# A change to a kernel

A Trainium2 kernel in Tile. Each change is traced through the code before it is run; then its result is given, and at the end why.

## The inputs

From the reference program:

~~~python
kernel_name = 'mk_adj_preln_d2_adj_256_fd6e89'
def setup_inputs(seed: int = 0):
    np.random.seed(seed)
    _w = jnp.asarray
    def _rec_inputs():
        import jax
        import jax.numpy as jnp
        _gk = jax.random.key(seed)
        x = -0.0002928 + 1 * jax.random.normal(jax.random.fold_in(_gk, 1), (16, 1024, 256), jnp.float32)
        _a = jax.random.bernoulli(jax.random.fold_in(_gk, 2), 0.0078125, (1024, 1024))
        _a = jnp.logical_or(_a, jnp.swapaxes(_a, -1, -2))
        _a = jnp.logical_or(_a, jnp.eye(1024, dtype=bool))
        _af = _a.astype(jnp.float32)
        _af = _af * jax.random.uniform(jax.random.fold_in(_gk, 3), (1024, 1024), jnp.float32, 0.05, 5.06092)
        adj = _af
        return x, adj
    x, adj = _rec_inputs()
    def _L0_gnn_setup():
        import jax, jax.numpy as jnp
        import numpy as np
        HEADS = 4
        key = jax.random.key(seed)
        k1, k2, k3 = jax.random.split(key, 3)
        B, N, C = (16, 1024, 256)
        x = jax.random.normal(k1, (B, N, C), dtype=jnp.float32)
        para = jnp.ones((1, C, 32, 32), dtype=jnp.float32)
        adj = jax.random.normal(k2, (N, N), dtype=jnp.float32)
        kv_w = jax.random.normal(k3, (C, 2 * C), dtype=jnp.float32) * 0.02
        return {'x': x, 'para': para, 'adj': adj, 'kv_w': kv_w}
    _L0_gnn_all = _L0_gnn_setup()
    _L0_gnn_in = {k: v for k, v in _L0_gnn_all.items() if k in ('para', 'kv_w', )}
    del _L0_gnn_all
    def _L1_gnn_setup():
        import jax, jax.numpy as jnp
        import numpy as np
        EPS = 1e-05
        def _batchnorm(x, gamma, beta):
            mu = jnp.mean(x, axis=0)
            var = jnp.var(x, axis=0)
            return (x - mu) * jax.lax.rsqrt(var + EPS) * gamma + beta
        key = jax.random.key(seed)
        ks = jax.random.split(key, 4)
        b, n, d, h, o = (32, 2048, 256, 512, 256)
        features = jax.random.normal(ks[0], (b, n, d), dtype=jnp.float32)
        A = jax.random.uniform(ks[1], (n, n), dtype=jnp.float32)
        lim1 = float(np.sqrt(6.0 / (d + h)))
        W1 = jax.random.uniform(ks[2], (h, d), minval=-lim1, maxval=lim1, dtype=jnp.float32)
        b1 = jnp.zeros((h,), jnp.float32)
        lim2 = float(np.sqrt(6.0 / (h + o)))
        W2 = jax.random.uniform(ks[3], (o, h), minval=-lim2, maxval=lim2, dtype=jnp.float32)
        b2 = jnp.zeros((o,), jnp.float32)
        g1 = jnp.ones((h,), jnp.float32)
        be1 = jnp.zeros((h,), jnp.float32)
        g2 = jnp.ones((o,), jnp.float32)
        be2 = jnp.zeros((o,), jnp.float32)
        return {'features': features, 'A': A, 'W1': W1, 'b1': b1, 'g1': g1, 'be1': be1, 'W2': W2, 'b2': b2, 'g2': g2, 'be2': be2}
    _L1_gnn_all = _L1_gnn_setup()
    _L1_gnn_in = {k: v for k, v in _L1_gnn_all.items() if k in ('W1', 'b1', 'g1', 'be1', 'W2', 'b2', 'g2', 'be2', )}
    del _L1_gnn_all
    return {
        "x": x,
        "adj": adj,
        "L0_gnn_para": _L0_gnn_in["para"],
        "L0_gnn_kv_w": _L0_gnn_in["kv_w"],
        "L1_gnn_W1": _L1_gnn_in["W1"],
        "L1_gnn_b1": _L1_gnn_in["b1"],
        "L1_gnn_g1": _L1_gnn_in["g1"],
        "L1_gnn_be1": _L1_gnn_in["be1"],
        "L1_gnn_W2": _L1_gnn_in["W2"],
        "L1_gnn_b2": _L1_gnn_in["b2"],
        "L1_gnn_g2": _L1_gnn_in["g2"],
        "L1_gnn_be2": _L1_gnn_in["be2"],
    }
~~~

## The kernel

This version passes the check below. Parts that the changes do not touch are left out, as marked.

~~~python
import math
from contextlib import ExitStack
import concourse.bass as bass
import concourse.tile as tile
from concourse import mybir
from concourse.bass import ts
from concourse.masks import make_identity
from concourse._compat import with_exitstack
F32 = mybir.dt.float32
AF = mybir.ActivationFunctionType
ALU = mybir.AluOpType
AX = mybir.AxisListType
PSUM = bass.MemoryType.PSUM
DRAM = bass.MemoryType.DRAM
P = 128
# ... lines 16 to 22 left out
def fast_path(
# ... lines 24 to 26 left out
    adj: bass.AP,
# ... lines 28 to 39 left out
):
    nc = tc.nc
    B, N, C = x.shape
    HD = C // HEADS
    F1 = W1.shape[0]
    NC = N // P
    CC = C // P
    FC = F1 // P
    NH = N // 512
    TT = B * N // 512
    SCALE = (1.0 + 1e-06) / (math.sqrt(HD) + 1e-06)
    const = ctx.enter_context(tc.tile_pool(name="fconst", bufs=1))
    dram = ctx.enter_context(tc.tile_pool(name="fdram", bufs=1, space=DRAM))
    x1_d = [dram.tile([N, C], F32, tag=f"fx1_{b}", name=f"fx1_{b}") for b in range(B)]
    row_d = [dram.tile([N], F32, tag=f"frow_{b}", name=f"frow_{b}") for b in range(B)]
    hT_d = [dram.tile([CC, P, N], F32, tag=f"fhT_{b}", name=f"fhT_{b}") for b in range(B)]
# ... lines 56 to 61 stand in the diff
    z1_d = [dram.tile([P, FC, 512], F32, tag=f"fz1_{t}", name=f"fz1_{t}") for t in range(TT)]
    ident = const.tile([P, P], F32, tag="ident", name="f_ident")
    make_identity(nc, ident)
    ones = const.tile([P, 32], F32, tag="ones", name="f_ones")
    nc.vector.memset(ones, 1.0)
    mhalf = const.tile([P, NC], F32, tag="mhalf", name="f_mhalf")
    nc.vector.memset(mhalf, -0.5)
    def column(src, n, name):
        t = const.tile([P, n], F32, tag=name, name=f"f_{name}")
        nc.gpsimd.dma_start(t, src.rearrange("(f p) -> p f", p=P))
        return t
    b1_t, g1_t, be1_t = column(b1, FC, "b1"), column(g1, FC, "g1"), column(be1, FC, "be1")
    b2_t, g2_t, be2_t = column(b2, CC, "b2"), column(g2, CC, "g2"), column(be2, CC, "be2")
    lasting = ctx.enter_context(tc.tile_pool(name="flasting", bufs=1))
    LASTING = ["z"] * 4 + [None] * 2 + ["w2n", "w2T"]
# ... lines 77 to 81 left out
    class BatchNorm:
# ... lines 83 to 105 left out
        def affine(self, f0, f1):
            at = slice(f0, f1)
            nc.vector.tensor_mul(self.s[:, at], self.rstd[:, at], self.gamma[:, at])
            if self.offset is not None:
                for f in range(f0, f1):
                    one = slice(f, f + 1)
                    nc.vector.scalar_tensor_tensor(
# ... lines 113 to 117 left out
                        ALU.add,
# ... lines 119 to 142 left out
    ps_o = ctx.enter_context(tc.tile_pool(name="fps_o", bufs=1, space=PSUM))
    ps_t = ctx.enter_context(tc.tile_pool(name="fps_t", bufs=1, space=PSUM))
    with ExitStack() as stage:
        ps_s = stage.enter_context(tc.tile_pool(name="fps_s", bufs=3, space=PSUM))
        big = stage.enter_context(tc.tile_pool(name="fbig", bufs=1))
        two = stage.enter_context(tc.tile_pool(name="ftwo", bufs=2))
        w4 = stage.enter_context(tc.tile_pool(name="fw4", bufs=5))
        pp = stage.enter_context(tc.tile_pool(name="fpp", bufs=NC))
        ow = stage.enter_context(tc.tile_pool(name="fow", bufs=1))
        small = stage.enter_context(tc.tile_pool(name="fsmall", bufs=2))
        st1 = big.tile([P, FC, TT, 6], F32, tag="st1", name="f_st1")
        bn1.st = st1
        def load_x(b, step=NC):
            xt = big.tile([P, NC, C], F32, tag="x", name=f"f_x_{b}")
            from_x = x[b].rearrange("(c p) d -> p c d", p=P)
            for c in range(0, NC, step):
                nc.sync.dma_start(xt[:, c : c + step, :], from_x[:, c : c + step, :])
            return xt
        xs, xr = {0: load_x(0, 2)}, {}
        adj_t = []
        for c in range(NC):
            if LASTING[c] is None:
                t = big.tile([P, N], F32, tag=f"adj{c}", name=f"f_adj_{c}")
# ... lines 166 to 169 left out
            nc.sync.dma_start(t, adj[ts(c, P), :])
            adj_t.append(t)
        kvw_t = big.tile([P, CC, 2 * C], F32, tag="kvw", name="f_kvw")
        nc.sync.dma_start(kvw_t, kv_w.rearrange("(c p) d -> p c d", p=P))
        para_v = para.rearrange("o (c p) h w -> p (o c) (h w)", p=P)
        class Norm:
# ... lines 176 to 198 left out
            def vector_scale(self, c0, c1):
# ... lines 200 to 203 left out
                nc.vector.tensor_reduce(
                    self.sums[:, c0:c1], self.h[:, c0:c1, :], AX.X, ALU.add
# ... lines 206 to 247 left out
        def prepare_end(b):
            norms[b].relu(0, NC)
            hs[b] = norms.pop(b).h
        def prepare_row(b):
            cols[b] = small.tile([P, NC], F32, tag="col", name=f"f_col_{b}")
            nc.vector.tensor_scalar_mul(cols[b], sums_of[b], -0.5 / C)
            row = big.tile([P, N], F32, tag="row", name=f"f_row_{b}")
            rows[b] = row
            if b > 0:
                nc.sync.dma_start(row_d[b].rearrange("(c p) -> p c", p=P), sums_of[b])
                nc.sync.dma_start(row, row_d[b].unsqueeze(0).to_broadcast([P, N]))
                return
            ps = ps_s.tile([P, NC, P], F32, tag="s", name=f"f_rps_{b}")
            for c in range(NC):
                nc.tensor.transpose(
                    ps[:, c, :], sums_of[b][:, c : c + 1].to_broadcast([P, P]), ident
                )
            first = ps.rearrange("p c q -> p (c q)")
            second = ps_s.tile([P, NC, P], F32, tag="s", name="f_rps2_0")
            for c in range(NC):
                nc.tensor.transpose(
                    second[:, c, :], sums_of[0][:, c : c + 1].to_broadcast([P, P]), ident
                )
            w = w4.tile([P, N], F32, tag="w4", name="f_w_0_0")
            for g in range(NH):
                at = slice(512 * g, 512 * (g + 1))
                nc.scalar.activation(
                    w[:, at], first[:, at], AF.Abs, bias=cols[0][:, 0:1], scale=0.5 / C
                )
                nc.scalar.activation(w[:, at], w[:, at], AF.Tanh)
            nc.vector.tensor_copy(row, second.rearrange("p c q -> p (c q)"))
            for g in range(NH):
                at = slice(512 * g, 512 * (g + 1))
                nc.vector.scalar_tensor_tensor(
                    w[:, at], w[:, at], 1.0, adj_t[0][:, at], ALU.subtract, ALU.mult
                )
            ws[0, 0] = w
        def weights(b, c):
            differences(b, c)
            masked(b, c)
# ... lines 288 to 295 left out
        def masked_aside(b, c):
# ... lines 297 to 300 left out
            nc.gpsimd.tensor_mul(w, w, adj_t[c])
        def masked(b, c):
            w = ws[b, c]
            nc.vector.scalar_tensor_tensor(w, w, 1.0, adj_t[c], ALU.subtract, ALU.mult)
        hTs = {}
        def turn_h(b):
            hTs[b] = []
            for d, queue in enumerate((nc.sync, nc.gpsimd)):
                t = pp.tile([P, 4, NC, 32], F32, tag="acc", name=f"f_hQ_{b}_{d}", bufs=2)
# ... lines 310 to 313 left out
                to = pp.tile([P, N], F32, tag="p", name=f"f_hT_{b}_{d}")
                for a in range(4):
                    for k in range(4):
                        queue.dma_start(
                            to[ts(k, 32), ts(a, 32 * NC)],
                            t[ts(a, 32), k].rearrange("i c r -> i (c r)"),
                        )
                hTs[b].append(to)
        class Seven:
            def __init__(self, b, name, n, c, turned, part, kt, sums):
                self.b, self.name, self.n, self.c = b, name, n, c
                self.turned, self.part, self.kt, self.all_sums, self.ps = turned, part, kt, sums, {}
                score, o = (ps_s, "s"), (ps_o, "o")
                self.banks = {
                    "x": score,
                    2: (ps_t, "t"),
# ... lines 330 to 367 left out
            def copy(self, i, j):
                nc.scalar.copy(self.c(i, j), self.ps["x"])
            def add(self, i, j, m):
                nc.vector.tensor_add(self.c(i, j), self.c(i, j), self.ps[m])
        def h_sums(b, hT):
            t23 = ow.tile([P, 2, 512], F32, tag="sums", name=f"f_kt23_{b}")
            kt4 = pp.tile([P, 2, 512], F32, tag="acc", name=f"f_kt4_{b}", bufs=2)[:, 0]
# ... lines 375 to 382 left out
        def projections(b, kT, v, part, kt, sums):
# ... lines 384 to 386 left out
            K = Seven(b, "k", 0, lambda i, j: kT[:, i, ts(j, 512)], False, part, kt, sums)
            return V, K
        def graph(b, between):
            gps = [ps_s.tile([P, N], F32, tag="s", name=f"f_gps_{b}_{d}") for d in range(CC)]
            hT = None
            para_t = []
            for c in range(NC):
                for step in between.get(c, ()):
                    step()
                if c == 5:
                    for d in range(CC):
                        t = w4.tile([P, N], F32, tag="w4", name=f"f_para_{b}_{d}")
                        nc.sync.dma_start(t, para_v[:, d, :])
                        para_t.append(t)
                w = ws.pop((b, c))
# ... lines 402 to 412 left out
                if c == 0:
                    hT = hTs.pop(b)
                if b == 0 and c == NC - 2:
                    part, kt = h_sums(b, hT)
            for step in between.get(NC, ()):
                step()
            kT = big.tile([P, CC, N], F32, tag="kT", name=f"f_kT_{b}")
            qT = big.tile([P, CC, N], F32, tag="qT", name=f"f_qT_{b}")
            v = big.tile([P, NC, C], F32, tag="v", name=f"f_v_{b}")
            def queries(d):
                nc.vector.tensor_mul(qT[:, d, :], gps[d], para_t[d])
                nc.scalar.activation(qT[:, d, :], qT[:, d, :], AF.Relu, scale=-SCALE)
            for step in between.get("late", ()):
                step()
            if b == 0:
                V, K = projections(b, kT, v, part, kt, key_sums[0])
                V.product(1)
                V.copy(0, 0)
                for d in range(CC):
# ... lines 432 to 437 stand in the diff
                V.copy(1, 0)
                V.product(7)
                K.product(2)
                K.add(0, 0, 2)
                V.product(5)
# ... lines 443 to 448 stand in the diff
                V.add(1, 0, 4)
                V.product(3)
                V.copy(0, 1)
                K.product(5)
                K.copy(1, 1)
                K.product(7)
                K.add(1, 0, 7)
                K.add(1, 1, 7)
                K.product(4)
                K.add(1, 0, 4)
                for d in range(CC):
                    nc.scalar.activation(qT[:, d, :], qT[:, d, :], AF.Relu, scale=-SCALE)
                K.product(3)
                K.copy(0, 1)
                return qT, kT, v
            for d in range(CC):
                ps = ps_s.tile([P, N], F32, tag="s", name=f"f_kps_{b}_{d}")
# ... lines 466 to 474 left out
                nc.scalar.copy(kT[:, d, :], ps)
                queries(d)
            for step in values(b, hT, v):
                step()
            return qT, kT, v
        def values(b, hT, v):
            copies = []
            for c4 in range(0, NC, 4):
                ps = ps_s.tile([P, 4, C], F32, tag="s", name=f"f_vps_{b}_{c4}")
# ... lines 484 to 492 left out
                copies.append(
# ... lines 494 to 502 left out
        def pair_sums(b, n0, n1):
            n = n1 - n0
            a = h_pairs(b, n0, n1)
            t = pp.tile([P, 4, 2, P], F32, tag="p", name=f"f_gs_{b}_{n0}")
# ... lines 507 to 514 left out
        def turn_h_aside(b):
            for d in range(CC):
                t = pp.tile([P, 4, NC, 32], F32, tag="p", name=f"f_hQ_{b}_{d}")
# ... lines 518 to 521 left out
                to = hT_d[b][d].rearrange("(k i) n -> i k n", k=4)
                for a in range(4):
                    nc.gpsimd.dma_start(
                        to[:, :, ts(a, 32 * NC)],
                        t[ts(a, 32)].rearrange("i k c r -> i k (c r)"),
                    )
        def graph_seven(b, left, norm, load_more, last):
            gps = {
                d: ps_s.tile([P, N], F32, tag="s", name=f"f_gps_{b}_{d}") for d in reversed(range(CC))
            }
            add0, collect, invert, spread, scale, add1 = left
            w5th = pp.tile([P, N], F32, tag="acc", name=f"f_w_{b}_5", bufs=2)
            rest = pp.tile([P, 2, 4, P], F32, tag="acc", name=f"f_gsr_{b}", bufs=2)
            sums_h = ow.tile([P, 4, 2, P], F32, tag="oT", name=f"f_gs_{b}", bufs=2)
            later = [pp.tile([P, N], F32, tag="p", name=f"f_w_{b}_{c}") for c in (6, 7)]
# ... lines 537 to 540 left out
            for d in range(CC):
                t = pp.tile([P, N], F32, tag="p", name=f"f_hT_{b}_{d}")
                nc.sync.dma_start(t, hT_d[b][d])
                hT.append(t)
            qT = big.tile([P, CC, N], F32, tag="qT", name=f"f_qT_{b}")
            nc.sync.dma_start(qT, para_v)
            load_more(0, 2)
            kT = big.tile([P, CC, N], F32, tag="kT", name=f"f_kT_{b}")
            v = big.tile([P, NC, C], F32, tag="v", name=f"f_v_{b}")
            room = kT.rearrange("p d (h k) -> p (d h) k", h=2)
# ... lines 551 to 570 left out
            x = ps_t.tile([P, 512], F32, tag="t", name=f"f_gpsx_{b}")
            m7 = ps_o.tile([P, 512], F32, tag="o", name=f"f_gps7_{b}")
# ... lines 573 to 606 left out
            sums = big.tile([P, 2, 4, P], F32, tag="row", name=f"f_kvs_{b}")
# ... lines 608 to 658 left out
            for c in range(NC):
                ws.pop((b, c))
            def relu_queries(d):
                nc.scalar.activation(qT[:, d, :], qT[:, d, :], AF.Relu, scale=-SCALE)
            V, K = projections(b, kT, v, part, kt, sums)
# ... lines 664 to 667 left out
            V.add(0, 0, 2)
            for d in range(CC):
                nc.vector.tensor_mul(qT[:, d, :], both(d), qT[:, d, :])
# ... lines 671 to 683 left out
            V.add(1, 0, 7)
            V.add(1, 1, 7)
# ... lines 686 to 688 left out
            V.add(1, 0, 4)
# ... lines 690 to 693 left out
            if last:
                K.add(0, 0, 2)
# ... lines 696 to 707 left out
            else:
                norm.relu(0, 4, False)
                K.add(0, 0, 2)
# ... lines 711 to 718 left out
            def late():
                K.add(1, 0, 7)
                K.add(1, 1, 7)
                K.add(1, 0, 4)
# ... lines 723 to 728 left out
            return (qT, kT, v), todo
        def attention(b, qT, kT, v, hooks, aside, behind):
            steps = [(g, pair) for g in range(NH) for pair in range(HEADS // 2)]
            p_of, acc_of, odd_of, oT_of, o_of, red_of = {}, {}, {}, {}, {}, {}
            def scores(s, within=None, before_last=(), after_last=()):
                g, pair = steps[s]
                for m in range(NC):
                    ps = ps_s.tile([P, 2, 512], F32, tag="s", name=f"f_s_{b}_{s}_{m}")
                    for e in range(2):
                        rows_e = slice(e * HD, (e + 1) * HD)
                        nc.tensor.matmul(
                            ps[:, e, :],
                            kT[rows_e, pair, ts(m, P)],
                            qT[rows_e, pair, ts(g, 512)],
# ... lines 743 to 745 left out
                    p = pp.tile([P, 2, 512], F32, tag="p", name=f"f_p_{b}_{s}_{m}")
                    nc.scalar.activation(p, ps, AF.Exp)
                    p_of[s, m] = p
                    if m == 1:
                        acc = pp.tile(
# ... lines 751 to 754 left out
                    elif m == 3:
                        odd = ow.tile([P, 2, 16, 32], F32, tag="sums", name=f"f_sums_{b}_{s}")
# ... lines 757 to 759 left out
                    elif m > 3:
                        to = flat if m % 2 else acc_of[s]
                        nc.vector.tensor_add(to, to, p)
                    if m == 5 and within:
                        within()
                for step in before_last:
                    step()
                nc.vector.tensor_add(acc_of[s], acc_of[s], flat)
                for step in after_last:
                    step()
            def partial(s):
                g, pair = steps[s]
                t = odd_of.pop(s)
                nc.vector.transpose(
                    t.rearrange("p e j i -> p (e j i)"),
                    acc_of.pop(s).rearrange("p e q -> p (e q)"),
# ... lines 776 to 780 left out
                nc.vector.tensor_reduce(red_of[g][:, pair], t, AX.X, ALU.add)
            def values(s):
                g, pair = steps[s]
                o_of[s] = ps_o.tile([P, 512], F32, tag="o", name=f"f_o_{b}_{s}")
                for m in range(NC):
                    p = p_of.pop((s, m))
# ... lines 787 to 794 left out
                if pair == 0:
                    oT_of[g] = ow.tile(
                        [P, HEADS // 2, 4, 4, 32], F32, tag="oT", name=f"f_oT_{b}_{g}", bufs=2
                    )
                nc.vector.transpose(
                    oT_of[g][:, pair].rearrange("p j c i -> p c j i"),
                    o_of.pop(s).rearrange("p (c j i) -> p c j i", c=4, j=4),
                )
            def finish(g):
                kept = {}
                def collect():
                    t = ow.tile([32, RECS, 4], F32, tag="parts", name=f"f_parts_{b}_{g}")
                    red = red_of.pop(g).rearrange("p h e j -> p (h e j)")
# ... lines 808 to 810 left out
                def invert():
                    t = small.tile([32, HEADS // 2, 2, 16], F32, tag="rec", name=f"f_rec_{b}_{g}")
                    every = t.rearrange("p h e j -> p (h e j)")
                    nc.vector.tensor_reduce(every, kept["parts"], AX.X, ALU.add)
# ... lines 815 to 826 left out
                def scale():
                    oT = oT_of.pop(g)
                    blocks = oT.rearrange("p h j c i -> p (h j c) i")
# ... lines 830 to 837 left out
                    t = ow.tile(
                        [P, HEADS // 2, 4, 4, 32],
                        F32,
                        tag="att",
                        name=f"f_att_{b}_{g}",
                    )
                    for a in range(4):
                        for j in range(4):
                            queue = nc.sync if a < 2 else nc.gpsimd
                            queue.dma_start(
                                t[ts(j, 32), :, a].rearrange("r h c i -> r h (c i)"),
                                oT[ts(a, 32), :, j].rearrange("r h c i -> r h (c i)"),
                            )
                    kept["att"] = t
                def add():
                    here = xr[b][:, 4 * g : 4 * g + 4, :].rearrange("p c (h i) -> p c h i", i=32)
                    nc.vector.tensor_add(
                        here, here, kept["att"].rearrange("p h a c i -> p c (h a) i")
                    )
                return [collect, invert, spread, scale, add]
            first = finish(0)
            collect, invert, spread, scale, add = first
            for i in range(len(steps)):
                scores(
                    i,
                    collect if i == 2 else None,
                    [
                        *hooks.get(i, ()),
# ... lines 866 to 875 left out
            return [add] + finish(1)
        KH = NC // 2
        def block(k, j):
            return ahatT[:, KH * k : KH * (k + 1), ts(j, 512)]
        def third_tiles(b, k):
            return [
                pp.tile([P, 2, 512], F32, tag="p", name=f"f_t{k}_{b}_{i}") for i in range(KH // 2)
# ... lines 883 to 905 left out
        def sums_of_h(b, h1):
            def pair_of_sums(n):
                return pp.tile([P, 2, KH, P], F32, tag="acc", name=f"f_hs{n}_{b}", bufs=2)
# ... lines 909 to 916 left out
        def linear1(b, h1, thirds, between, made=None):
# ... lines 918 to 930 left out
            def new(n):
                return ps_s.tile([P, 512], F32, tag="s", name=f"f_aps{n}_{b}")
# ... lines 933 to 936 left out
            if b + 2 == B:
                spare = big.tile([P, 4, 512], F32, tag="v", name="f_u")
            else:
                spare = [
                    t[:, i]
                    for t in (
                        ow.tile([P, 2, 512], F32, tag="oT", name=f"f_u{n}_{b}", bufs=2)
# ... lines 944 to 960 left out
            between[0]()
# ... lines 962 to 964 left out
            between[1]()
# ... lines 966 to 973 left out
            between[2](agg, spare[:, 0:2] if b + 2 == B else None)
        FH = FC // 2
# ... lines 976 to 985 left out
        def make_key_sums():
            t = pp.tile([P, 8, P], F32, tag="acc", name="f_kvs", bufs=2)
# ... lines 988 to 995 left out
            key_sums.append(t.rearrange("p (m n) q -> p m n q", m=2))
        key_sums = []
        def load_w1_sums(b):
            t = pp.tile([P, 4, FH * P], F32, tag="p", name=f"f_w1s_{b}")
            nc.sync.dma_start(t, w1s_d)
            return t
        def linear1_seven(b, agg, sums, up, middle, between_adds, ending):
            t23 = pp.tile([P, 2, 512], F32, tag="p", name=f"f_zt23_{b}")
            t4 = pp.tile([P, 2, 512], F32, tag="acc", name=f"f_zt4_{b}", bufs=2)
# ... lines 1005 to 1021 left out
            def new(n):
                return ps_s.tile([P, FH, 512], F32, tag="s", name=f"f_zps{n}_{b}")
# ... lines 1024 to 1035 left out
            def add_biased(i, j, ps):
                for n in range(FH):
                    f = FH * i + n
                    nc.vector.scalar_tensor_tensor(
                        c[i, j][:, n, :], ps[n], b1_t[:, f : f + 1], up[:, n, :], ALU.add, ALU.add
# ... lines 1041 to 1069 left out
            m3 = [
                ps_t.tile([P, 512], F32, tag="t", name=f"f_zps3a_{b}"),
                ps_o.tile([P, 512], F32, tag="o", name=f"f_zps3b_{b}"),
# ... lines 1073 to 1079 left out
        def linear1_out(b, g, aggT, parts=range(0, FC, 2)):
            t = NH * b + g
            for f2 in parts:
                ps = ps_s.tile([P, 2, 512], F32, tag="s", name=f"f_zps_{t}_{f2}")
# ... lines 1084 to 1113 left out
        ):
            sums = []
            def first():
                early()
                if b + 1 < B:
                    sums.append(load_w1_sums(b))
            def second(agg, up):
                turning()
                if up is None:
                    up = ow.tile([P, 2, 512], F32, tag="oT", name=f"f_u4_{b}", bufs=2)
# ... lines 1124 to 1137 left out
            linear1(
                b, h1, thirds, [first, late, second if b + 1 < B else very_last], made
            )
        def leave(b):
            nc.sync.dma_start(x1_d[b].rearrange("(c p) d -> p c d", p=P), xr[b])
        def again(b):
            xr[b] = load_x(b)
        def arrive(b):
            if b < B:
                xs[b] = load_x(b)
        ahatT = big.tile([P, NC, N], F32, tag="ahatT", name="f_ahatT")
        ROW = P // NC
        def columns(i):
            view = ahatT.rearrange("p m (i q) -> p m i q", i=NC)
            return view[:, :, :, ROW * i : ROW * (i + 1)]
        def as_columns(nodes):
            return nodes.rearrange("p (q i) -> p i q", i=NC)
        deg = small.tile([P, NC], F32, tag="deg", name="f_deg", bufs=1)
        rsum = small.tile([P, NC], F32, tag="rsum", name="f_rsum", bufs=1)
# ... lines 1157 to 1182 stand in the diff
            nc.scalar.activation(
                unused(f"r{m}"), adj_t[m], AF.Copy, accum_out=rsum[:, m : m + 1]
            )
        def column_sums(m):
            nc.scalar.activation(
                ahatT[:, m, :], ahatT[:, m, :], AF.Copy, accum_out=deg[:, m : m + 1]
            )
        def diagonal():
            on = unused("d").rearrange("p (m q) -> p m q", q=P)
            for m in range(NC):
# ... lines 1193 to 1199 stand in the diff
            nc.gpsimd.tensor_tensor(dinv, deg, mhalf, ALU.pow)
        def roots_row():
            t = pp.tile([P, N], F32, tag="p", name="f_drow")
            ps = ps_s.tile([P, NC, P], F32, tag="s", name="f_drowps")
            for c in range(NC):
                nc.tensor.transpose(ps[:, c, :], dinv[:, c : c + 1].to_broadcast([P, P]), ident)
            nc.scalar.copy(
                t.rearrange("p (i c q) -> p c i q", i=NC, c=NC),
                ps.rearrange("p c (q i) -> p c i q", i=NC),
            )
            drow.append(t)
        def scale_adj(m):
            nc.vector.scalar_tensor_tensor(
                ahatT[:, m, :], ahatT[:, m, :], dinv[:, m : m + 1], drow[0], ALU.mult, ALU.mult
            )
# ... lines 1215 to 1220 left out
        def turn_weights(src, to, out, n):
            k = N // (n * P)
            t = to.rearrange("p (k q n r) -> p k q n r", k=k, q=4, n=n)
# ... lines 1224 to 1231 left out
                )
        with tc.manual_schedule(engines={ENG.PE, ENG.Activation, ENG.DVE, ENG.Pool, ENG.SP}):
            BY_VECTOR = 6
            HALF = NC // 2
            sums_of[0] = small.tile([P, NC], F32, tag="sums", name="f_sums_0")
            norm = Norm(xs[0], "a0", sums_of[0])
            norm.stats(0, HALF)
            norm.invert(0, HALF)
            norm.stats(HALF, BY_VECTOR)
            norm.shifts(0, HALF)
            norm.stats(BY_VECTOR, NC)
            norm.invert(HALF, NC)
            norm.vector_relu(BY_VECTOR, NC)
            norm.relu(0, HALF, False)
            norm.shifts(HALF, NC)
# ... lines 1247 to 1259 stand in the diff
            def load_w1T():
                nc.sync.dma_start(w1T, w1T_d)
            qkv = graph(
# ... lines 1263 to 1309 stand in the diff
                    if b == 0:
                        for c in range(2):
                            hooks.setdefault(c, []).append(lambda c=c: weights(b + 1, c))
                    else:
                        for i, c in enumerate((0, 2, 3, 4)):
                            hooks.setdefault(i, []).append(lambda c=c: differences(b + 1, c))
                            aside[i] = [lambda c=c: masked_aside(b + 1, c)]
                        aside[1].append(lambda: differences(b + 1, 1))
# ... lines 1318 to 1324 stand in the diff
                else:
                    hooks[0] = [lambda norm=norm: norm.relu(0, NC, False)]
                    w2T = lasting.tile([P, FC, C], F32, tag="w2T", name="f_w2T")
                    nc.sync.dma_start(w2T, w2T_d)
                left = attention(b, *qkv, hooks, aside, behind)
                def more(c):
                    return lambda: weights(b + 1, c)
                norm = Norm(xr[b], f"b{b}")
                between = {
                    0: [
                        lambda: turn_h(b + 1), more(2), left[0], left[1], left[2], more(3),
                        left[3], left[4], more(4),
                    ],
                    1: [more(5)],
                    2: [more(6), lambda: norm.stats(0, 4)],
# ... lines 1340 to 1345 left out
                if b == 0:
                    scale = [lambda m=m: scale_adj(m) for m in range(NC)]
                    between[3].insert(0, roots_row)
                    between[4] = scale[:3] + between[4] + [scale[3]]
                if b + 1 < B:
# ... lines 1351 to 1354 left out
                    if b == 0:
                        qkv = graph(b + 1, between)
# ... lines 1357 to 1360 left out
                    if b == 0:
                        for step in scale[4:]:
                            step()
                        thirds = make_thirds(b)
                if b + 2 < B:
                    made = None
                    if b > 0:
                        made = sums_of_h(b, norm.h)
                        todo.pop(0)()
                    linear1_all(
# ... lines 1371 to 1373 left out
                        lambda: ([step() for step in todo], prepare_start(b + 2)),
                        lambda: (prepare_end(b + 2), pair_sums(b + 2, 0, 2)),
                        lambda: (prepare_row(b + 2), again(b + 1)),
# ... lines 1377 to 1382 left out
                else:
                    def first():
# ... lines 1385 to 1399 left out
                    for step in left[:3]:
                        step()
# ... lines 1402 to 1405 left out
                    linear1_all(
# ... lines 1407 to 1409 left out
                        first,
# ... lines 1411 to 1416 left out
    with ExitStack() as stage:
        io = stage.enter_context(tc.tile_pool(name="fio", bufs=NH * (AHEAD - 3) + 1))
        big = stage.enter_context(tc.tile_pool(name="fbig2", bufs=1))
        xts = {}
        HOMES = [(io, "x1", None)] * NH
        def load_x1(b, homes=None, places=None):
            xts[b] = []
            for h in range(NH):
# ... lines 1425 to 1432 left out
                xts[b].append(t)
        st2 = big.tile([P, CC, TT, 6], F32, tag="st2", name="f_st2")
        with tc.manual_schedule(engines={ENG.PE, ENG.Activation, ENG.DVE, ENG.Pool, ENG.SP}):
            bn1.affine(FC - 2, FC)
            z2 = big.tile([P, CC, B - 1, N], F32, tag="z2", name="f_z2")
# ... lines 1438 to 1463 left out
            class Pair:
# ... lines 1465 to 1468 left out
                def load(self):
                    p = self.p
                    t0, t1 = self.t
# ... lines 1472 to 1474 left out
                    self.b[0, 0] = fetch(t0, 0, new("b11"))
                    self.b[0, 1] = fetch(t1, 0, new("b12"))
                    self.b[1, 1] = fetch(t1, 2, new("b22"))
                    self.b[1, 0] = fetch(t0, 2)
# ... lines 1479 to 1500 left out
                def add(self, j, c, ps):
# ... lines 1502 to 1505 left out
                def m2(self):
                    ps = bank(f"f_zm2_{self.p}")
                    self.mult(ps, a(0, 1), self.b[1, 0], True)
                    self.add(0, 0, ps)
# ... lines 1510 to 1520 left out
                def out(self, j):
                    self.add(j, 1, self.m)
            def flag_bad():
                bad = const.tile([32, 4], F32, tag="bad", name="f_bad")
                nc.vector.tensor_reduce(bad[:, 0:1], most, AX.X, ALU.max)
                nc.vector.tensor_reduce(bad[:, 1:2], least, AX.X, ALU.min)
# ... lines 1527 to 1542 left out
            SEVEN = range(1, B - 1)
# ... lines 1544 to 1547 left out
            def aside(name):
                return [
                    ps_o.tile([P, 512], F32, tag="o", name=f"{name}_0"),
                    ps_t.tile([P, 512], F32, tag="t", name=f"{name}_1"),
                ]
            begun = {0: aside("f_z2ps_0"), 1: [bank(f"f_z2ps_1_{c}") for c in range(CC)]}
            first = pairs[SEVEN[0]]
            first.load()
# ... lines 1556 to 1561 left out
            for k, j in ((0, 0), (0, 1), (1, 1), (1, 0)):
                first.relu(k, j)
            pairs[SEVEN[1]].load()
            first.sums13()
            first.sums24()
            for t in range(2):
                plain_out(t, begun[t])
            first.m1()
            first.keep(0, 0)
# ... lines 1571 to 1629 left out
            triples = big.tile([P, 4, 3], F32, tag="triples", name="f_triples")
            SPLIT = TT // 2
            for k, n in enumerate((SPLIT, TT - 1 - SPLIT)):
                nc.vector.memset(triples[:, k, 0:1], float(n * 512))
            def gather(k, t0, t1):
                nc.vector.bn_aggr(
                    triples[:, k, 1:3],
                    st2[:, CC - 1, t0:t1, :].rearrange("p t s -> p (t s)"),
                )
                one = triples[:, k, 2:3]
                nc.vector.tensor_scalar_mul(one, one, float((t1 - t0) * 512))
# ... lines 1641 to 1656 left out
            def scaled(out, src, c, by_scalar):
# ... lines 1658 to 1660 left out
                else:
                    nc.vector.tensor_scalar(out, src, s, t, ALU.mult, ALU.add)
# ... lines 1663 to 1673 left out
            def turn_out(b, h, c, ps):
                for i in range(4):
                    nc.tensor.transpose(
                        ps[:, i, ts(c, P)], ready[b, c][:, ts(4 * h + i, P)], ident
                    )
            for b in range(B):
                xt = xts.pop(b)
# ... lines 1681 to 1718 left out
def gnn_kernel(
# ... lines 1720 to 1722 left out
    adj: bass.AP,
# ... lines 1724 to 1734 left out
):
    args = (x, adj, para, kv_w, W1, b1, g1, be1, W2, b2, g2, be2, out)
# ... lines 1737 to 1742 left out
def general_path(
# ... lines 1744 to 1746 left out
    adj: bass.AP,
# ... lines 1748 to 1758 left out
):
    nc = tc.nc
    B, N, C = x.shape
    HD = C // HEADS
    F1 = W1.shape[0]
    NC = N // P
# ... lines 1765 to 1769 left out
    const = ctx.enter_context(tc.tile_pool(name="const", bufs=1))
    dram = ctx.enter_context(tc.tile_pool(name="dram", bufs=1, space=DRAM))
    ps_s = ctx.enter_context(tc.tile_pool(name="ps_s", bufs=2, space=PSUM))
    ps_t = ctx.enter_context(tc.tile_pool(name="ps_t", bufs=2, space=PSUM))
    ps_o = ctx.enter_context(tc.tile_pool(name="ps_o", bufs=2, space=PSUM))
    x1_d = [dram.tile([P, NC, C], F32, tag=f"x1_{b}", name=f"x1_{b}") for b in range(B)]
    z1_d = [dram.tile([P, FC, 512], F32, tag=f"z1_{t}", name=f"z1_{t}") for t in range(TT)]
    ident = const.tile([P, P], F32, tag="ident", name="ident")
    make_identity(nc, ident)
# ... lines 1779 to 1804 left out
    with ExitStack() as stage:
        big = stage.enter_context(tc.tile_pool(name="big", bufs=1))
        two = stage.enter_context(tc.tile_pool(name="two", bufs=2))
        w4 = stage.enter_context(tc.tile_pool(name="w4", bufs=3))
        pp = stage.enter_context(tc.tile_pool(name="pp", bufs=8))
        ptp = stage.enter_context(tc.tile_pool(name="ptp", bufs=3))
        small = stage.enter_context(tc.tile_pool(name="small", bufs=3))
# ... lines 1812 to 1816 left out
        adj_t = big.tile([P, NC, N], F32, tag="adj", name="adj_t")
        for c in range(NC):
            nc.sync.dma_start(adj_t[:, c, :], adj[ts(c, P), :])
        kvw_t = big.tile([P, CC, 2 * C], F32, tag="kvw", name="kvw_t")
        nc.sync.dma_start(kvw_t, kv_w.rearrange("(c p) d -> p c d", p=P))
        para_t = big.tile([P, CC, N], F32, tag="para", name="para_t")
# ... lines 1823 to 1825 left out
        w1T = big.tile([P, CC, F1], F32, tag="w1T", name="w1T")
        for d in range(CC):
            ps = ps_t.tile([P, FC, P], F32, tag="t", name=f"w1ps_{d}")
            for f in range(FC):
                nc.tensor.transpose(ps[:, f, :], w1n[:, f, ts(d, P)], ident)
# ... lines 1831 to 1855 left out
        def prepare(b, xt):
# ... lines 1857 to 1860 left out
            hT = big.tile([P, CC, N], F32, tag="hT", name=f"hT_{b}")
            for d in range(CC):
                for g in range(NH):
                    ps = ps_t.tile([P, 4, P], F32, tag="t", name=f"hps_{b}_{d}_{g}")
                    for i in range(4):
                        nc.tensor.transpose(ps[:, i, :], h[:, 4 * g + i, ts(d, P)], ident)
                    nc.vector.tensor_copy(hT[:, d, ts(g, 512)], ps.rearrange("p i q -> p (i q)"))
            row = big.tile([P, N], F32, tag="row", name=f"row_{b}")
            for g in range(NH):
                ps = ps_t.tile([P, 512], F32, tag="t", name=f"rps_{b}_{g}")
# ... lines 1871 to 1876 left out
        def graph(b, h, hT, row, col):
            gps = [ps_s.tile([P, N], F32, tag="s", name=f"gps_{b}_{d}") for d in range(CC)]
            for c in range(NC):
# ... lines 1880 to 1882 left out
                nc.vector.scalar_tensor_tensor(
                    w, w, 1.0, adj_t[:, c, :], ALU.subtract, ALU.mult
# ... lines 1885 to 1894 left out
            kT = big.tile([P, CC, N], F32, tag="kT", name=f"kT_{b}")
            for d in range(CC):
                for g in range(NH):
                    ps = ps_t.tile([P, 512], F32, tag="t", name=f"kps_{b}_{d}_{g}")
# ... lines 1899 to 1906 left out
                    nc.scalar.copy(kT[:, d, ts(g, 512)], ps)
            qT = big.tile([P, CC, N], F32, tag="qT", name=f"qT_{b}")
            for d in range(CC):
                nc.vector.tensor_mul(qT[:, d, :], gps[d], para_t[:, d, :])
                nc.scalar.activation(qT[:, d, :], qT[:, d, :], AF.Relu, scale=-SCALE)
            v = big.tile([P, NC, C], F32, tag="v", name=f"v_{b}")
            for c in range(0, NC, 2):
                ps = ps_t.tile([P, 2, C], F32, tag="t", name=f"vps_{b}_{c}")
# ... lines 1915 to 1924 left out
            return qT, kT, v
        def scores(b, pair, quarter, j, qT, kT, group):
            c = 2 * quarter + j
            for e in range(2):
                rows = slice(e * HD, (e + 1) * HD)
                s = ps_s.tile([P, N], F32, tag="s", name=f"s_{b}_{pair}_{c}_{e}")
                for g in range(NH):
                    nc.tensor.matmul(
                        s[:, ts(g, 512)],
                        qT[rows, pair, ts(c, P)],
                        kT[rows, pair, ts(g, 512)],
# ... lines 1936 to 1939 left out
                nc.vector.tensor_reduce(
                    group["nmax"][:, i : i + 1], s, AX.X, ALU.max, negate=True
                )
                p = pp.tile([P, N], F32, tag="p", name=f"p_{b}_{pair}_{c}_{e}")
# ... lines 1944 to 1951 left out
        def turn(group, m):
            b, pair, quarter = group["id"]
            ps = ps_t.tile([P, 2, 2, P], F32, tag="t", name=f"tps_{b}_{pair}_{quarter}_{m}")
            for e in range(2):
                for j in range(2):
                    nc.tensor.transpose(ps[:, e, j, :], group["p"][2 * j + e][:, ts(m, P)], ident)
            pt = ptp.tile([P, 2, 2 * P], F32, tag="pt", name=f"pt_{b}_{pair}_{quarter}_{m}")
            to, of = pt.rearrange("p e n -> p (e n)"), ps.rearrange("p e j n -> p (e j n)")
# ... lines 1960 to 1981 left out
        def add_to_x(group, xt):
            b, pair, quarter = group["id"]
            oT = ptp.tile([P, 2 * P], F32, tag="oT", name=f"oT_{b}_{pair}_{quarter}", bufs=2)
# ... lines 1985 to 2033 left out
        ahatT = big.tile([P, NC, N], F32, tag="ahatT", name="ahatT")
        deg = small.tile([P, NC], F32, tag="deg", name="deg", bufs=1)
        rsum = small.tile([P, NC], F32, tag="rsum", name="rsum", bufs=1)
        diag = small.tile([P, NC], F32, tag="diag", name="diag", bufs=1)
        for m in range(NC):
# ... lines 2039 to 2047 left out
            on = small.tile([P, P], F32, tag="on", name=f"on_{m}", bufs=1)
# ... lines 2049 to 2055 left out
        for g in range(NH):
            ps = ps_t.tile([P, 4, P], F32, tag="t", name=f"drowps_{g}")
            for i in range(4):
                c = 4 * g + i
                on = small.tile([P, P], F32, tag="on", name=f"on2_{c}", bufs=1)
# ... lines 2061 to 2068 left out
        for b in range(B):
# ... lines 2070 to 2072 left out
            qT, kT, v = graph(b, *ready)
# ... lines 2074 to 2100 left out
    with ExitStack() as stage:
        big = stage.enter_context(tc.tile_pool(name="big2", bufs=1))
# ... lines 2103 to 2159 left out
def kernel(**inputs):
# ... lines 2161 to 2167 left out
    for name in _INS:
        a = _np.ascontiguousarray(inputs[name])
        arrays[f"in_{name}_dram"] = a
        args.append(nc.dram_tensor(f"in_{name}_dram", a.shape, _mybir.dt.from_np(a.dtype), kind="ExternalInput").ap())
    for i, (shape, dtype) in enumerate(_OUTS):
        dt = _mybir.dt.from_np(_np.dtype(dtype))
        args.append(nc.dram_tensor(f"out_{i}_dram", shape, dt, kind="ExternalOutput").ap())
# ... lines 2175 to 2179 left out
~~~

## The check

Each version is built for the chip and then run in the instruction-level simulator with its race detector on. The run must end, and the outputs must be finite and agree with the reference within bounds. A version can fail by a data race, a semaphore race, a deadlock, NaN or inf, wrong values, a read of memory that it has not written, or a refusal by the build. The simulator fills memory that was never written with NaN and refuses most reads of bytes that still belong to an earlier tile. Tile gives a tile its slot at its first write; tiles of one tag take their slots in the order in which the code first writes them, while other ready work may be reordered; a deadlock over slots is found when the kernel is built. The race detector takes semaphore waits and drains, with what follows from them, as order. Queue order serves between TensorE's matmuls and transposes, except in the row-tile case below; on another engine it does not order a compute instruction's write after an earlier compute instruction's read, whatever the distance. It also counts as data races, when nothing orders them, two engines on one PSUM bank and 32-partition quadrant, reads included; two matmuls from different row tiles of one tiling mode into one bank and quadrant; and two Pool instructions in which different Q7 cores both read or both write the same 16 partitions, the cores being counted from each operand's start partition. A wait on an engine's compute instruction covers its earlier compute instructions. Most reads of SBUF or PSUM bytes last written under another tensor's name are refused, padding included.

## Change 1, to the kernel above

~~~diff
--- before.py
+++ after.py
@@ -56,6 +56,7 @@
     gs_d = [dram.tile([P, 4 * NC // 2, P], F32, tag=f"fgs_{b}", name=f"fgs_{b}") for b in range(B)]
     w1T_d = dram.tile([P, CC, F1], F32, tag="fw1T", name="fw1T")
     w2T_d = dram.tile([P, FC, C], F32, tag="fw2T", name="fw2T")
+    adjT_d = dram.tile([N, N], F32, tag="fadjT", name="fadjT")
     w1s_d = dram.tile([P, 4, FC * P // 2], F32, tag="fw1s", name="fw1s")
     kvs_d = dram.tile([P, 8, P], F32, tag="fkvs", name="fkvs")
     t_d = [dram.tile([P, 4, 512], F32, tag=f"ft_{k}", name=f"ft_{k}") for k in range(3)]
@@ -432,6 +433,8 @@
                     nc.vector.tensor_mul(qT[:, d, :], gps[d], para_t[d])
                 V.product(2)
                 V.add(0, 0, 2)
+                for step in between["first"]:
+                    step()
                 K.product(1)
                 K.copy(0, 0)
                 V.product(6)
@@ -443,6 +446,8 @@
                 V.copy(1, 1)
                 V.add(1, 0, 7)
                 V.add(1, 1, 7)
+                for step in between["then"]:
+                    step()
                 K.product(6)
                 K.copy(1, 0)
                 V.product(4)
@@ -1157,26 +1162,35 @@
         diag = small.tile([P, NC], F32, tag="diag", name="f_diag", bufs=1)
         dinv = small.tile([P, NC], F32, tag="dinv", name="f_dinv", bufs=1)
         drow = []
-        def turn_adj(i):
-            ps = ps_s.tile([P, NC, P], F32, tag="s", name=f"f_adjps_{i}")
-            for m in range(NC):
-                nc.tensor.transpose(ps[:, m, :], adj_t[i][:, ts(m, P)], ident)
-            turned_adj[i] = ps
-        turned_adj = {}
-        def place_adj(i, copy):
-            copy(columns(i), turned_adj.pop(i).rearrange("p m (q i) -> p m i q", i=NC))
-        def turn_adj_aside(i):
-            turned_adj[i] = [
-                ps_o.tile([P, NC // 2, P], F32, tag="o", name=f"f_adjpsa_{i}"),
-                ps_t.tile([P, NC // 2, P], F32, tag="t", name=f"f_adjpsb_{i}"),
-            ]
-            for m in range(NC):
-                nc.tensor.transpose(
-                    turned_adj[i][m // 4][:, m % 4, :], adj_t[i][:, ts(m, P)], ident
-                )
-        def place_adj_aside(i, copy):
-            for n, ps in enumerate(turned_adj.pop(i)):
-                copy(columns(i)[:, 4 * n : 4 * n + 4], ps.rearrange("p m (q i) -> p m i q", i=NC))
+        stage_rows = ahatT.rearrange("p m x -> p (m x)").rearrange("p (k t r) -> p k t r", k=32, t=NC)
+        by_rows = adj.rearrange("(u i) d -> i u d", i=NC)
+        adj_rows = {}
+        def load_adj(n, queue):
+            t = big.tile([P, 2, N], F32, tag=("kT", "qT", "v", "kT")[n], name=f"f_adjr_{n}")
+            first = 64 * (n % 2)
+            for a in range(4):
+                queue.dma_start(
+                    t[ts(a, 32)],
+                    by_rows[2 * a + n // 2, first : first + 64].rearrange("(e r) d -> r e d", e=2),
+                )
+            adj_rows[2 * n], adj_rows[2 * n + 1] = t[:, 0], t[:, 1]
+        def turn_adj(t):
+            nc.vector.transpose(
+                stage_rows[:, :, t], adj_rows.pop(t).rearrange("p (k s) -> p k s", s=32)
+            )
+        def store_adj(half):
+            to = adjT_d.rearrange("(k s) (a g x) -> g a s k x", s=32, a=4, g=2)[half]
+            for a in range(4):
+                nc.gpsimd.dma_start(
+                    to[a],
+                    stage_rows[ts(a, 32), :, 4 * half : 4 * half + 4].rearrange(
+                        "p k t r -> p k (t r)"
+                    ),
+                )
+        def reload_adj():
+            whole = adjT_d.rearrange("(m p) x -> p m x", p=P)
+            for m in range(0, NC, 2):
+                nc.sync.dma_start(ahatT[:, m : m + 2], whole[:, m : m + 2])
         def unused(name):
             return pp.tile([P, N], F32, tag="p", name=f"f_unused_{name}")
         def row_sums(m):
@@ -1193,7 +1207,7 @@
                 block = columns(m)[:, m]
                 nc.gpsimd.tensor_mul(as_columns(on[:, m, :]), block, as_columns(ident))
                 nc.gpsimd.tensor_add(block, block, as_columns(ident))
-            nc.vector.tensor_reduce(diag, on, AX.X, ALU.add)
+            return lambda: nc.vector.tensor_reduce(diag, on, AX.X, ALU.add)
         def roots():
             nc.vector.tensor_add(deg, rsum, deg)
             nc.vector.tensor_sub(deg, deg, diag)
@@ -1247,13 +1261,10 @@
             norm.relu(HALF, BY_VECTOR, False)
             norm.vector_scale(BY_VECTOR, NC)
             hs[0] = norm.h
-            turn_adj(0)
-            place_adj(0, nc.vector.tensor_copy)
             xs[1] = load_x(1)
+            for n in range(3):
+                load_adj(n, nc.gpsimd)
             prepare_row(0)
-            turn_adj(1)
-            turn_adj_aside(2)
-            place_adj(1, nc.vector.tensor_copy)
             weights(0, 1)
             w1n = load_rows(W1, FC, "w1")
             w1T = big.tile([P, CC, F1], F32, tag="w1T", name="f_w1T")
@@ -1263,47 +1274,37 @@
                 0,
                 {
                     0: [lambda: weights(0, 2), lambda: turn_h(0)],
-                    1: [
-                        lambda: place_adj_aside(2, nc.vector.tensor_copy),
-                        lambda: weights(0, 3),
-                        lambda: turn_adj(3),
-                        lambda: place_adj(3, nc.scalar.copy),
-                    ],
+                    1: [lambda: turn_adj(0), lambda: weights(0, 3)],
                     2: [
                         lambda: weights(0, 4),
+                        lambda: turn_adj(1),
+                        lambda: load_adj(3, nc.sync),
+                        lambda: weights(0, 5),
                         lambda: turn_weights(w1n, unused("w1Q"), w1T_d, FC),
                         lambda: prepare_start(1),
-                        lambda: turn_adj_aside(4),
-                        lambda: place_adj_aside(4, nc.vector.tensor_copy),
                     ],
                     3: [
-                        lambda: weights(0, 5),
-                        lambda: turn_adj(5),
-                        lambda: place_adj(5, nc.vector.tensor_copy),
+                        lambda: weights(0, 6),
+                        lambda: turn_adj(2),
+                        lambda: turn_adj(3),
+                        lambda: store_adj(0),
+                        lambda: weights(0, 7),
                     ],
-                    4: [
-                        lambda: weights(0, 6),
-                        lambda: weights(0, 7),
-                        lambda: turn_adj_aside(6),
-                        lambda: place_adj_aside(6, nc.vector.tensor_copy),
-                        *(lambda m=m: row_sums(m) for m in range(NC)),
-                    ],
-                    5: [
-                        lambda: turn_adj(7),
-                        lambda: place_adj(7, nc.vector.tensor_copy),
-                    ],
+                    4: [lambda m=m: row_sums(m) for m in range(NC)],
                     6: [
                         lambda: prepare_end(1),
                         make_key_sums,
                         load_w1T,
                         lambda: again(0),
                     ],
-                    8: [lambda: prepare_row(1)],
+                    "first": [lambda: turn_adj(4), lambda: turn_adj(5), lambda: prepare_row(1)],
+                    "then": [lambda: turn_adj(6), lambda: turn_adj(7), lambda: store_adj(1)],
                 },
             )
             w2n = load_rows(W2, CC, "w2")
             w2Q, w1s_t = (w4.tile([P, N], F32, tag="w4", name=f"f_{n}") for n in ("w2Q", "w1s"))
-            diagonal()
+            reload_adj()
+            sum_diagonal = diagonal()
             for b in range(B):
                 hooks, aside, behind = {}, {}, None
                 if b + 1 < B:
@@ -1318,7 +1319,8 @@
                         behind = lambda: masked(b + 1, 1)
                     if b == 0:
                         for m in range(NC):
-                            hooks.setdefault(m // 2, []).append(lambda m=m: column_sums(m))
+                            hooks.setdefault((m + 4) // 3, []).append(lambda m=m: column_sums(m))
+                        hooks[2].append(sum_diagonal)
                         hooks[1].append(lambda: turn_weights(w2n, w2Q, w2T_d, CC))
                         hooks[2].append(make_w1_sums)
                         hooks[3].append(roots)
~~~

### Trace

1. The diff, in order.
 - Adds DRAM tile `adjT_d` [1024, 1024].
 - In the `b == 0` branch of `graph`, runs `between["first"]` after `V.add(0, 0, 2)` and `between["then"]` after `V.add(1, 1, 7)`.
 - Replaces the TensorE turning of adj (tags "s", "o", "t") by `load_adj` (pool `big`, tags kT, qT, v, kT), `turn_adj` (DVE transpose into `stage_rows`, a view of `ahatT`), `store_adj` (to `adjT_d`) and `reload_adj` (back to `ahatT`).
 - `diagonal` returns its reduction instead of issuing it.
 - Before `prepare_row(0)`, issues three loads on the Pool queue.
 - Rewrites the step table of `graph(0)`; adds `reload_adj()` and `sum_diagonal`.
 - Moves `column_sums` to hooks `(m + 4) // 3`.

2. Is the layout right? `load_adj(n)` puts at partition 32a+r, half e, the adj row `(64*(n%2) + 32e + r)*8 + 2a + n//2`. For n=0, a=0, r=0, e=0 that is row 0; for n=1, a=1, e=1, r=3 it is (64+32+3)*8+2 = 794; for n=3, a=3, e=1, r=31 it is 127*8+7 = 1023. With t = 2n+e, t = 4g+ub, where i = 2a+g and u = 32ub+r. The transpose gives `stage_rows[32a+s, k, t, r]` = adj[8u+i, 32k+s].

3. `store_adj(g)` writes `adjT_d[32k+s, 256a+128g+x]` with x = 32ub+r = u, so column 128i+u of row d holds adj[8u+i, d]. The removed code placed adj[128i'+8q+i, 128m+p] at `ahatT[p, m, 128i + 16i' + q]`, and u = 16i'+q. `reload_adj` puts row 128m+p at `ahatT[p, m]`. The two agree, so values close. Shapes: the store moves [32, 32, 128] to [32, 32, 128], and (t r) merges because t steps 32 over a unit r of 32. No DMA transposes or casts, and no operand lies in PSUM.

4. Is anything read before it is written under its name? All eight t are turned before the second store, and both halves are stored before `reload_adj`. `adjT_d` and `ahatT` are tracked tiles, so the reload's read follows the stores' writes, and its write of `ahatT` follows their reads. The Trainium skill's DMA page says that two DMAs on the same engines are unordered without the completion semaphore; the dependency through the tiles supplies that wait.

5. `between["first"]` and `between["then"]` are indexed only inside `if b == 0:`, which returns. `graph(1)` is called with the other dictionary and takes the later path, so no missing key. Key 8 is dropped, and `between.get(NC, ())` allows that. `hooks[2]` exists when `sum_diagonal` is appended: (m+4)//3 for m=0..7 is 1,1,2,2,2,3,3,3.

6. Slots now. `big` has `bufs=1`, so each tag has one slot. The loads go: n=0 to kT (t=0,1), n=1 to qT (t=2,3), n=2 to v (t=4,5), n=3 to kT (t=6,7). A slot frees after the last reader of its tile, that is, after both turns. `turn_adj(0)` and `(1)` run in steps 1 and 2, and `load_adj(3, nc.sync)` comes after `turn_adj(1)`: that reuse closes. `turn_adj(2)` and `(3)` run in step 3, before the `nc.vector.tensor_mul(qT[:, d, :], gps[d], para_t[d])` that first writes qT: that closes too.

7. Is the kT slot free at its first write in `graph(0)`? The first writes of tag kT are, in code order, `f_adjr_0`, `f_adjr_3`, `f_kT_0`. The K object's target is printed: `lambda i, j: kT[:, i, ts(j, 512)]`, and `copy` is `nc.scalar.copy(self.c(i, j), self.ps["x"])`. So `K.copy(0, 0)` is a ScalarE write to `f_kT_0`, and it comes after "first". `f_adjr_3` is read by `turn_adj(6)` and `turn_adj(7)`, which stand in "then", later in the code. `K.copy(0, 0)` must therefore wait for those two DVE instructions.

8. Can DVE reach them? The section is inside `tc.manual_schedule(engines={ENG.PE, ENG.Activation, ENG.DVE, ENG.Pool, ENG.SP})`, where the order of each engine is the written one. Between "first" and "then", DVE has `K.add(0, 0, 2)`, which is `nc.vector.tensor_add(self.c(i, j), self.c(i, j), self.ps[m])` and reads `kT[:, 0, 0:512]`. That is the block `K.copy(0, 0)` writes. So DVE stops at `K.add(0, 0, 2)` until `K.copy(0, 0)` finishes, `K.copy(0, 0)` waits for the slot, and the slot waits for `turn_adj(6)` and `(7)` behind that same DVE add. The cycle has no exit. The `V.add(1, 1, 7)` before "then" ties a second knot: it needs `V.copy(1, 1)`, a ScalarE copy queued behind `K.copy(0, 0)`.

9. Does the v slot fare better? `f_adjr_2` holds it for t=4,5, turned in "first". `V.copy(0, 0)` and `V.add(0, 0, 2)` come before "first". V's target lambda is on a left-out line; if it is in `v`, as `projections(b, kT, v, ...)` suggests, `V.copy(0, 0)` waits for `turn_adj(4)`, which DVE issues only after `V.add(0, 0, 2)`, which needs that copy. This would be the earlier stop of the same kind, but step 8 does not depend on it.

10. Could another order rescue step 8? `turn_adj(6)` needs only its load, so a scheduler free to hoist it past the DVE adds would escape. The printed manual schedule names DVE and ScalarE, and tiles of one tag are first written in code order, so `f_kT_0` cannot take the slot before `f_adjr_3` does either.

11. Remaining places. `diagonal()` on Pool reads `ahatT` after the reload through the same tile. The deferred reduction reads `on` on DVE in hook 2, before `roots` in hook 3 uses `diag`; `column_sums` up to m=7 are also in hook 3, appended before `roots`. No second fault shows here.

12. Weighing: the layout, the DRAM round trip and the keys close. The kT slot closes a cycle on every schedule that keeps the written order, before any output exists. The forecast is a deadlock over slots, met when the kernel is built.

Verdict before the run: it deadlocks (chance of passing: 8 in 100).

### Result

The version deadlocked.

~~~text
DeadlockException: Deadlock detected!
Tile f_v_0_546 (needed by I-552, InstTensorCopy from kernel.py::370) is waiting for a slot of tag 'v' of pool 'fbig' (bufs=1); all of that tag's slots are held by f_adjr_2_312.
If the tiles on a line above must be live at the same time, raise bufs= for their tag or give some of them another tag.
  line 2177, in kernel: with _tile.TileContext(nc) as tc:
~~~

## Trying a fix

Step 9 found it: `f_v_0_546`, needed by I-552, cannot take the one `v` slot from `f_adjr_2_312`; steps 7 and 8 give the same slip on `kT`. All four last turns must precede the projections; key 8 does that and keeps the tags and loads.

~~~diff
--- before.py
+++ after.py
@@ -1298,6 +1298,7 @@
                         lambda: again(0),
                     ],
-                    "first": [lambda: turn_adj(4), lambda: turn_adj(5), lambda: prepare_row(1)],
-                    "then": [lambda: turn_adj(6), lambda: turn_adj(7), lambda: store_adj(1)],
+                    8: [lambda t=t: turn_adj(t) for t in range(4, 8)],
+                    "first": [lambda: prepare_row(1)],
+                    "then": [lambda: store_adj(1)],
                 },
             )
~~~

Turns 4 to 7 now precede the first writes of `f_v_0` and `f_kT_0`, and `load_adj(3, nc.sync)` waits only for `turn_adj(1)`, so both cycles open. No tile is added. The risk is hidden behind the first stop: `on` keeps one of eight `p` slots until hook 2, so the eighth exponential of a step must reuse a slot freed by `values`, whose call is left out. That likely closes; a pass is favoured. Chance of passing: 77 in 100.

The patched version passed the check.

The pass confirms that no `v` or `kT` cycle is left; the patched version was not run on a chip. The patch cures the fault and gives up turns among the products. "All four last turns must precede the projections" is too strong: `turn_adj(6)` and `(7)` need only stand ahead of `K.add(0, 0, 2)` in the DVE's order, since that add is the first DVE work that waits for `K.copy(0, 0)`; `"first"` could hold them. The forecast's reuse of a slot freed by `values` guessed at left-out lines.

## Why change 1 failed

A one-slot tag passes on only after its tile's last reader, and under the manual schedule that reader must not stand behind work that waits for the next owner. Both follow from `bufs=1` and the written order. Before the change the turned blocks went through PSUM tiles tagged "s", "o" and "t", so adj staging took no slot of `v` or `kT`.

On a chip. The build stops while the instructions are being ordered, so no program exists and nothing reaches a chip.

The trace in hindsight. Step 9 describes the reported cycle, but conditionally, because V's target lambda is on a left-out line; the message settles that doubt. Step 8 decided the forecast through `kT` instead. That cycle follows from printed lines, but the build stopped at `v` first, so it was never met alone; the patched version removes both cycles together. Step 12 rests on the `kT` cycle; its forecast of a deadlock over slots at the build is right. The layout numbers of steps 2 and 3 recount correctly. The first result did not test the places of step 11. The patched version uses key 8 again, for the turns, and its pass bears out the layout and the places of step 11 for the check.

To carry over. When a change borrows a one-slot tag for staging tiles, check that each staging tile's last reader stands, in its engine's fixed order, ahead of anything that waits on the next owner's first write.
